# Reordering of the first-chunk Mamba entry schedule, with the gate half's input-projection evacuation made a separate ScalarE step

A Trainium2 kernel in raw Bass, reviewed for correctness before it was run.

## The reference

~~~python
import numpy as np
import jax
import jax.numpy as jnp
def _softmax(x, axis=-1):
    return jax.nn.softmax(x, axis=axis)
def _gelu(x):
    return jax.nn.gelu(x, approximate=True)
def _silu(x):
    return jax.nn.silu(x)
def _sigmoid(x):
    return jax.nn.sigmoid(x)
def _layernorm(x, axis=-1, eps=1e-05):
    m = jnp.mean(x, axis=axis, keepdims=True)
    v = jnp.var(x, axis=axis, keepdims=True)
    return (x - m) / jnp.sqrt(v + eps)
def _scatter_add(tgt, idx, src, axis=0):
    return tgt.at[idx].add(src)
def _segment_sum(src, seg, n):
    return jax.ops.segment_sum(src, seg, n)
kernel_name = 'mk_macaron_d2_jaxref_r8_3be298'
def setup_inputs(seed: int=0):
    np.random.seed(seed)
    _w = jnp.asarray
    def _L0_attn_setup():
        import jax, jax.numpy as jnp
        import numpy as np
        import math
        D_MODEL = 256
        NUM_HEADS = 16
        D_K = D_MODEL // NUM_HEADS
        SEQ_LEN = 256
        BATCH = 2
        def _rope_cache(s):
            half = D_K // 2
            inv_freq = 1.0 / 10000.0 ** (jnp.arange(half, dtype=jnp.float32) / half)
            angles = jnp.arange(s, dtype=jnp.float32)[:, None] * inv_freq[None, :]
            return (jnp.cos(angles), jnp.sin(angles))
        def _apply_rope(x, cos, sin):
            x_even = x[..., 0::2]
            x_odd = x[..., 1::2]
            rot_even = x_even * cos - x_odd * sin
            rot_odd = x_even * sin + x_odd * cos
            return jnp.stack((rot_even, rot_odd), axis=-1).reshape(x.shape)
        key = jax.random.key(seed)
        ks = jax.random.split(key, 9)
        sc = 1.0 / math.sqrt(D_MODEL)
        return {'x': jax.random.normal(ks[0], (BATCH, SEQ_LEN, D_MODEL), jnp.float32), 'Wq': jax.random.normal(ks[1], (D_MODEL, D_MODEL), jnp.float32) * sc, 'bq': jax.random.normal(ks[2], (D_MODEL,), jnp.float32) * 0.01, 'Wk': jax.random.normal(ks[3], (D_MODEL, D_MODEL), jnp.float32) * sc, 'bk': jax.random.normal(ks[4], (D_MODEL,), jnp.float32) * 0.01, 'Wv': jax.random.normal(ks[5], (D_MODEL, D_MODEL), jnp.float32) * sc, 'bv': jax.random.normal(ks[6], (D_MODEL,), jnp.float32) * 0.01, 'Wo': jax.random.normal(ks[7], (D_MODEL, D_MODEL), jnp.float32) * sc, 'bo': jax.random.normal(ks[8], (D_MODEL,), jnp.float32) * 0.01}
    _L0_attn_in = _L0_attn_setup()
    def _L0_ffn_setup():
        import jax, jax.numpy as jnp
        import numpy as np
        D_MODEL = 256
        D_FF = 1024
        def absmean_quant(w):
            scale = jnp.mean(jnp.abs(w))
            mask = (jnp.abs(w) >= scale * 0.7).astype(w.dtype)
            return jnp.sign(w) * mask
        key = jax.random.key(seed)
        k_x, k_w1, k_w2 = jax.random.split(key, 3)
        x = jax.random.normal(k_x, (4, 512, D_MODEL), dtype=jnp.float32)
        w1 = jax.random.normal(k_w1, (D_FF, D_MODEL), dtype=jnp.float32)
        b1 = jnp.zeros((D_FF,), dtype=jnp.float32)
        w2 = jax.random.normal(k_w2, (D_MODEL, D_FF), dtype=jnp.float32)
        b2 = jnp.zeros((D_MODEL,), dtype=jnp.float32)
        return {'x': x, 'w1': w1, 'b1': b1, 'w2': w2, 'b2': b2}
    _L0_ffn_in = _L0_ffn_setup()
    def _L1_attn_setup():
        import jax, jax.numpy as jnp
        import numpy as np
        B, L, DM, DI, DN, DR, DC = (2, 128, 256, 512, 16, 128, 4)
        def _mamba_forward(hidden_states, in_proj_weight, conv1d_weight, x_proj_weight, dt_proj_weight, dt_proj_bias, A_log, D, out_proj_weight):
            b, l, dm = hidden_states.shape
            di, dc = conv1d_weight.shape
            dn = A_log.shape[1]
            dr = dt_proj_weight.shape[1]
            xz = jnp.einsum('bld,ed->ble', hidden_states, in_proj_weight)
            x, z = (xz[..., :di], xz[..., di:])
            xp = jnp.pad(x, ((0, 0), (dc - 1, 0), (0, 0)))
            x_conv = sum((xp[:, w:w + l, :] * conv1d_weight[:, w] for w in range(dc)))
            x_conv = jax.nn.silu(x_conv)
            x_dbl = jnp.einsum('bld,ed->ble', x_conv, x_proj_weight)
            dt_low = x_dbl[..., :dr]
            Bm = x_dbl[..., dr:dr + dn]
            Cm = x_dbl[..., dr + dn:]
            delta = jax.nn.softplus(jnp.einsum('blr,dr->bld', dt_low, dt_proj_weight) + dt_proj_bias)
            A = -jnp.exp(A_log)
            deltaA = jnp.exp(jnp.einsum('bld,dn->lbdn', delta, A))
            dBu = jnp.einsum('bld,bln,bld->lbdn', delta, Bm, x_conv)
            C_t = jnp.transpose(Cm, (1, 0, 2))
            def step(h, inp):
                dA, dbu, c = inp
                h = dA * h + dbu
                y = jnp.einsum('bdn,bn->bd', h, c)
                return (h, y)
            h0 = jnp.zeros((b, di, dn), dtype=x_conv.dtype)
            _, ys = jax.lax.scan(step, h0, (deltaA, dBu, C_t))
            y = jnp.transpose(ys, (1, 0, 2)) + x_conv * D
            y = y * jax.nn.silu(z)
            return jnp.einsum('bld,ed->ble', y, out_proj_weight)
        key = jax.random.key(seed)
        ks = jax.random.split(key, 8)
        hidden_states = jax.random.normal(ks[0], (B, L, DM), dtype=jnp.float32)
        in_proj_weight = jax.random.normal(ks[1], (2 * DI, DM), dtype=jnp.float32) * 0.02
        conv1d_weight = jax.random.normal(ks[2], (DI, DC), dtype=jnp.float32) * 0.2
        x_proj_weight = jax.random.normal(ks[3], (DR + 2 * DN, DI), dtype=jnp.float32) * 0.02
        dt_proj_weight = jax.random.normal(ks[4], (DI, DR), dtype=jnp.float32) * 0.02
        dt_proj_bias = jax.random.normal(ks[5], (DI,), dtype=jnp.float32) * 0.1 - 4.0
        A_log = jnp.log(jnp.broadcast_to(jnp.arange(1, DN + 1, dtype=jnp.float32), (DI, DN)))
        D = jnp.ones((DI,), dtype=jnp.float32)
        out_proj_weight = jax.random.normal(ks[6], (DM, DI), dtype=jnp.float32) * 0.02
        return {'hidden_states': hidden_states, 'in_proj_weight': in_proj_weight, 'conv1d_weight': conv1d_weight, 'x_proj_weight': x_proj_weight, 'dt_proj_weight': dt_proj_weight, 'dt_proj_bias': dt_proj_bias, 'A_log': A_log, 'D': D, 'out_proj_weight': out_proj_weight}
    _L1_attn_in = _L1_attn_setup()
    def _L1_ffn_setup():
        import jax, jax.numpy as jnp
        import numpy as np
        B, S, H = (4, 128, 256)
        E = 16
        K = 2
        I = 128
        N_SHARED = 2
        I_SHARED = I * N_SHARED
        RATIO = 0.1
        EPS = 1e-09
        def _swiglu(x, wg, wu, wd):
            return jax.nn.silu(x @ wg) * (x @ wu) @ wd
        key = jax.random.key(seed)
        ks = jax.random.split(key, 9)
        scale = 0.02
        x = jax.random.normal(ks[0], (B, S, H), dtype=jnp.float32)
        centroids = jax.random.normal(ks[1], (E, H), dtype=jnp.float32)
        gate_bias = jnp.zeros((E,), dtype=jnp.float32)
        wg_s = jax.random.normal(ks[2], (H, I_SHARED), dtype=jnp.float32) * scale
        wu_s = jax.random.normal(ks[3], (H, I_SHARED), dtype=jnp.float32) * scale
        wd_s = jax.random.normal(ks[4], (I_SHARED, H), dtype=jnp.float32) * scale
        wg = jax.random.normal(ks[5], (E, H, I), dtype=jnp.float32) * scale
        wu = jax.random.normal(ks[6], (E, H, I), dtype=jnp.float32) * scale
        wd = jax.random.normal(ks[7], (E, I, H), dtype=jnp.float32) * scale
        return {'x': x, 'centroids': centroids, 'gate_bias': gate_bias, 'wg_s': wg_s, 'wu_s': wu_s, 'wd_s': wd_s, 'wg': wg, 'wu': wu, 'wd': wd}
    _L1_ffn_in = _L1_ffn_setup()
    _d = {'L0_attn_x': _L0_attn_in['x'], 'L0_attn_Wq': _L0_attn_in['Wq'], 'L0_attn_bq': _L0_attn_in['bq'], 'L0_attn_Wk': _L0_attn_in['Wk'], 'L0_attn_bk': _L0_attn_in['bk'], 'L0_attn_Wv': _L0_attn_in['Wv'], 'L0_attn_bv': _L0_attn_in['bv'], 'L0_attn_Wo': _L0_attn_in['Wo'], 'L0_attn_bo': _L0_attn_in['bo'], 'L0_ffn_w1': _L0_ffn_in['w1'], 'L0_ffn_b1': _L0_ffn_in['b1'], 'L0_ffn_w2': _L0_ffn_in['w2'], 'L0_ffn_b2': _L0_ffn_in['b2'], 'L1_attn_in_proj_weight': _L1_attn_in['in_proj_weight'], 'L1_attn_conv1d_weight': _L1_attn_in['conv1d_weight'], 'L1_attn_x_proj_weight': _L1_attn_in['x_proj_weight'], 'L1_attn_dt_proj_weight': _L1_attn_in['dt_proj_weight'], 'L1_attn_dt_proj_bias': _L1_attn_in['dt_proj_bias'], 'L1_attn_A_log': _L1_attn_in['A_log'], 'L1_attn_D': _L1_attn_in['D'], 'L1_attn_out_proj_weight': _L1_attn_in['out_proj_weight'], 'L1_ffn_centroids': _L1_ffn_in['centroids'], 'L1_ffn_gate_bias': _L1_ffn_in['gate_bias'], 'L1_ffn_wg_s': _L1_ffn_in['wg_s'], 'L1_ffn_wu_s': _L1_ffn_in['wu_s'], 'L1_ffn_wd_s': _L1_ffn_in['wd_s'], 'L1_ffn_wg': _L1_ffn_in['wg'], 'L1_ffn_wu': _L1_ffn_in['wu'], 'L1_ffn_wd': _L1_ffn_in['wd']}
    _x0 = _d['L0_attn_x']
    _d['L0_attn_x'] = jax.random.normal(jax.random.fold_in(jax.random.key(seed), 1), (1, 1024, 256), dtype=_x0.dtype)
    del _x0
    return _d
def reference(L0_attn_x, L0_attn_Wq, L0_attn_bq, L0_attn_Wk, L0_attn_bk, L0_attn_Wv, L0_attn_bv, L0_attn_Wo, L0_attn_bo, L0_ffn_w1, L0_ffn_b1, L0_ffn_w2, L0_ffn_b2, L1_attn_in_proj_weight, L1_attn_conv1d_weight, L1_attn_x_proj_weight, L1_attn_dt_proj_weight, L1_attn_dt_proj_bias, L1_attn_A_log, L1_attn_D, L1_attn_out_proj_weight, L1_ffn_centroids, L1_ffn_gate_bias, L1_ffn_wg_s, L1_ffn_wu_s, L1_ffn_wd_s, L1_ffn_wg, L1_ffn_wu, L1_ffn_wd):
    def _L0_attn_ref(x, Wq, bq, Wk, bk, Wv, bv, Wo, bo):
        import jax, jax.numpy as jnp
        import numpy as np
        import math
        D_MODEL = 256
        NUM_HEADS = 16
        D_K = D_MODEL // NUM_HEADS
        SEQ_LEN = 256
        BATCH = 2
        def _rope_cache(s):
            half = D_K // 2
            inv_freq = 1.0 / 10000.0 ** (jnp.arange(half, dtype=jnp.float32) / half)
            angles = jnp.arange(s, dtype=jnp.float32)[:, None] * inv_freq[None, :]
            return (jnp.cos(angles), jnp.sin(angles))
        def _apply_rope(x, cos, sin):
            x_even = x[..., 0::2]
            x_odd = x[..., 1::2]
            rot_even = x_even * cos - x_odd * sin
            rot_odd = x_even * sin + x_odd * cos
            return jnp.stack((rot_even, rot_odd), axis=-1).reshape(x.shape)
        b, s, d = x.shape
        def proj(W, bias):
            y = jnp.einsum('bsd,ed->bse', x, W) + bias
            return y.reshape(b, s, NUM_HEADS, D_K).transpose(0, 2, 1, 3)
        Q, K, V = (proj(Wq, bq), proj(Wk, bk), proj(Wv, bv))
        cos, sin = _rope_cache(s)
        Q = _apply_rope(Q, cos, sin)
        K = _apply_rope(K, cos, sin)
        scores = jnp.einsum('bhqd,bhkd->bhqk', Q, K) * (1.0 / math.sqrt(D_K))
        causal = jnp.tril(jnp.ones((s, s), bool))
        scores = jnp.where(causal[None, None], scores, -jnp.inf)
        probs = jax.nn.softmax(scores, axis=-1)
        att = jnp.einsum('bhqk,bhkd->bhqd', probs, V)
        att = att.transpose(0, 2, 1, 3).reshape(b, s, d)
        return jnp.einsum('bsd,ed->bse', att, Wo) + bo
    def _L0_ffn_ref(x, w1, b1, w2, b2):
        import jax, jax.numpy as jnp
        import numpy as np
        D_MODEL = 256
        D_FF = 1024
        def absmean_quant(w):
            scale = jnp.mean(jnp.abs(w))
            mask = (jnp.abs(w) >= scale * 0.7).astype(w.dtype)
            return jnp.sign(w) * mask
        w1_q = absmean_quant(w1)
        w2_q = absmean_quant(w2)
        h = jnp.einsum('bsd,fd->bsf', x, w1_q) + b1
        h = jax.nn.gelu(h, approximate=False)
        out = jnp.einsum('bsf,df->bsd', h, w2_q) + b2
        return out
    def _L1_attn_ref(hidden_states, in_proj_weight, conv1d_weight, x_proj_weight, dt_proj_weight, dt_proj_bias, A_log, D, out_proj_weight):
        import jax, jax.numpy as jnp
        import numpy as np
        B, L, DM, DI, DN, DR, DC = (2, 128, 256, 512, 16, 128, 4)
        def _mamba_forward(hidden_states, in_proj_weight, conv1d_weight, x_proj_weight, dt_proj_weight, dt_proj_bias, A_log, D, out_proj_weight):
            b, l, dm = hidden_states.shape
            di, dc = conv1d_weight.shape
            dn = A_log.shape[1]
            dr = dt_proj_weight.shape[1]
            xz = jnp.einsum('bld,ed->ble', hidden_states, in_proj_weight)
            x, z = (xz[..., :di], xz[..., di:])
            xp = jnp.pad(x, ((0, 0), (dc - 1, 0), (0, 0)))
            x_conv = sum((xp[:, w:w + l, :] * conv1d_weight[:, w] for w in range(dc)))
            x_conv = jax.nn.silu(x_conv)
            x_dbl = jnp.einsum('bld,ed->ble', x_conv, x_proj_weight)
            dt_low = x_dbl[..., :dr]
            Bm = x_dbl[..., dr:dr + dn]
            Cm = x_dbl[..., dr + dn:]
            delta = jax.nn.softplus(jnp.einsum('blr,dr->bld', dt_low, dt_proj_weight) + dt_proj_bias)
            A = -jnp.exp(A_log)
            deltaA = jnp.exp(jnp.einsum('bld,dn->lbdn', delta, A))
            dBu = jnp.einsum('bld,bln,bld->lbdn', delta, Bm, x_conv)
            C_t = jnp.transpose(Cm, (1, 0, 2))
            def step(h, inp):
                dA, dbu, c = inp
                h = dA * h + dbu
                y = jnp.einsum('bdn,bn->bd', h, c)
                return (h, y)
            h0 = jnp.zeros((b, di, dn), dtype=x_conv.dtype)
            _, ys = jax.lax.scan(step, h0, (deltaA, dBu, C_t))
            y = jnp.transpose(ys, (1, 0, 2)) + x_conv * D
            y = y * jax.nn.silu(z)
            return jnp.einsum('bld,ed->ble', y, out_proj_weight)
        return _mamba_forward(hidden_states, in_proj_weight, conv1d_weight, x_proj_weight, dt_proj_weight, dt_proj_bias, A_log, D, out_proj_weight)
    def _L1_ffn_ref(x, centroids, gate_bias, wg_s, wu_s, wd_s, wg, wu, wd):
        import jax, jax.numpy as jnp
        import numpy as np
        B, S, H = (4, 128, 256)
        E = 16
        K = 2
        I = 128
        N_SHARED = 2
        I_SHARED = I * N_SHARED
        RATIO = 0.1
        EPS = 1e-09
        def _swiglu(x, wg, wu, wd):
            return jax.nn.silu(x @ wg) * (x @ wu) @ wd
        shared = _swiglu(x, wg_s, wu_s, wd_s) * RATIO
        affinity = jax.nn.sigmoid(jnp.einsum('bsh,eh->bse', x, centroids))
        biased = affinity + gate_bias
        _, top_idx = jax.lax.top_k(biased, K)
        top_aff = jnp.take_along_axis(affinity, top_idx, axis=-1)
        weights = top_aff / (top_aff.sum(-1, keepdims=True) + EPS)
        mask = (jax.nn.one_hot(top_idx, E, dtype=x.dtype) * weights[..., None]).sum(-2)
        routed = jnp.zeros_like(x)
        for e in range(E):
            routed = routed + mask[..., e:e + 1] * _swiglu(x, wg[e], wu[e], wd[e])
        return shared + routed
    x = L0_attn_x
    x = x + 0.5 * _L0_ffn_ref(_layernorm(x, axis=-1), L0_ffn_w1, L0_ffn_b1, L0_ffn_w2, L0_ffn_b2)
    x = x + _L0_attn_ref(_layernorm(x, axis=-1), L0_attn_Wq, L0_attn_bq, L0_attn_Wk, L0_attn_bk, L0_attn_Wv, L0_attn_bv, L0_attn_Wo, L0_attn_bo)
    x = x + 0.5 * _L0_ffn_ref(_layernorm(x, axis=-1), L0_ffn_w1, L0_ffn_b1, L0_ffn_w2, L0_ffn_b2)
    x = x + 0.5 * _L1_ffn_ref(_layernorm(x, axis=-1), L1_ffn_centroids, L1_ffn_gate_bias, L1_ffn_wg_s, L1_ffn_wu_s, L1_ffn_wd_s, L1_ffn_wg, L1_ffn_wu, L1_ffn_wd)
    x = x + _L1_attn_ref(_layernorm(x, axis=-1), L1_attn_in_proj_weight, L1_attn_conv1d_weight, L1_attn_x_proj_weight, L1_attn_dt_proj_weight, L1_attn_dt_proj_bias, L1_attn_A_log, L1_attn_D, L1_attn_out_proj_weight)
    x = x + 0.5 * _L1_ffn_ref(_layernorm(x, axis=-1), L1_ffn_centroids, L1_ffn_gate_bias, L1_ffn_wg_s, L1_ffn_wu_s, L1_ffn_wd_s, L1_ffn_wg, L1_ffn_wu, L1_ffn_wd)
    return x
_drawn_inputs = setup_inputs
def setup_inputs(seed=0):
    import zlib
    import numpy as np
    out = dict(_drawn_inputs(seed))
    spreads = {'L0_ffn_b1': (0.0, 0.1),
     'L0_ffn_b2': (0.0, 0.1),
     'L1_attn_D': (1.0, 0.2),
     'L1_ffn_gate_bias': (0.0, 0.1)}
    factors = {}
    for name, (base, spread) in spreads.items():
        noise = np.random.default_rng([zlib.crc32(name.encode()), seed]).standard_normal(out[name].shape)
        drawn = base * np.exp(spread * noise) if base else spread * noise
        out[name] = jnp.asarray(drawn.astype(out[name].dtype))
    for name, factor in factors.items():
        out[name] = (out[name] * factor).astype(out[name].dtype)
    return out
~~~

## The kernel before

This version read memory that it had not written, or went out of bounds:

~~~text
RuntimeError: Attempt to read data for sbuf tensor RB (id: 20) accessed memory that's potentially conflicting with
  - RBF (line 343, 
~~~

Parts that the change does not touch are left out, as marked.

~~~python
from contextlib import ExitStack
import numpy as np
import concourse.bass as bass
from concourse import mybir
F = mybir.dt.float32
R = mybir.dt.float32r
BF = mybir.dt.bfloat16
U32 = mybir.dt.uint32
ALU = mybir.AluOpType
ACT = mybir.ActivationFunctionType
AX = mybir.AxisListType.X
P = 128
S = 1024
D = 256
NT = S // P
CH = 512
NCH = S // CH
TC = CH // P
FF = 1024
NH = 16
DI = 512
DN = 16
NE = 16
EPS = 1e-5
NB = (2 * S + NE * (P - 1)) // P
WB = 4
RW = D + 4
NROW = 1 + 2 * S + NB * P
CONST = {}
# ... lines 30 to 34 left out
NCONST = _at
# ... lines 36 to 111 left out
LAG = 2
def heads_steps(ch, g):
    nk = ch * TC + TC
    for kt in range(nk + LAG):
# ... lines 116 to 121 left out
        if kt >= LAG:
            if kt == LAG and (ch or g):
                yield [("fin", *((ch, g - 1) if g else (0, 3)))]
            if ch and g == 0 and kt == LAG + 1:
# ... lines 126 to 190 left out
    needs = {}
    for k in groups:
        needs["sc", *k, 0, 0] = [("mtt", *k)]
    for u in range(2):
        needs["pj", 1, "q", u] = [later[-1][1][0]]
        needs["rp2", 1, "q", u] = [("sc", 0, 2 * u + 1, TC - 1, 3)]
        needs["diag", 1, 2 * u, 0] = [("rp2", 1, "q", u)]
    for g in range(4):
        needs["mzero", 1, g] = [("sc", 0, g, TC - 1, 3)]
        needs["diag", 1, g, 0] = needs.get(("diag", 1, g, 0), []) + [("mzero", 1, g)]
    yield from by_time([heads, *zeros, *asks, later, maxima], needs)
    yield [("fin", 1, 3)]
    yield [("attT", 1)]
    for i in range(TC):
        yield [("oproj", 1, i)]
PAIRS = [(b, min(NB, b + 2)) for b in range(0, NB, 2)]
GROUPS = [(a, min(NB, a + WB)) for a in range(0, NB, WB)]
MW = [("in", 0, 1536), ("in", 1536, 2048), ("xp", 0, 768), ("dt", 0, 512), ("outw", 0, 1024)]
def moe_steps(u):
    s = 3 + 2 * u
    yield [("mld", u)]
    yield [("route", u, 0)]
    stat0, stat1, rstd, nrm0, nrm1, tr, xn0, xn1 = norm_steps(s, 1)
    yield stat0 + stat1 + rstd + nrm0 + nrm1
    yield [("top", u, 0)] + tr + xn0 + xn1
    yield [("route", u, 1), ("top", u, 1), ("rank", u), ("wsp", u)]
    yield [("sgu", u, 0, 0), ("pos", u), ("scat", u), ("wts", u)]
    yield [("sgu", u, 0, 1), ("smid", u, 0, 0), ("sgu", u, 1, 0), ("smid", u, 0, 1), ("sdn", u, 0, 0)]
    yield [("sgu", u, 1, 1), ("smid", u, 1, 0), ("sdn", u, 0, 1), ("smid", u, 1, 1), ("sdn", u, 1, 0), ("sdn", u, 1, 1)]
    yield [("sadd", u), ("fetch", u, 0), ("fetch", u, 1)]
    aside = iter([[x] for k in range(len(MW)) for x in (("mwl", k), ("mws", k))]) if u == 0 else iter(())
    n = len(PAIRS)
    for i in range(n + 3):
        if i < n:
            yield [("e1", u, i)]
            b = PAIRS[i][1]
            gi = (b - 1) // WB
            if i % 2 == 0:
                yield [("ids", u, gi)]
            if (b % WB == 0 or b == NB) and gi + 2 < len(GROUPS):
                yield [("fetch", u, gi + 2)]
        if 0 <= i - 1 < n:
            yield [("e2", u, i - 1)]
        if 0 <= i - 2 < n:
            yield [("e3", u, i - 2)]
        if 0 <= i - 3 < n:
            yield [("e4", u, i - 3), ("back", u, i - 3)]
        yield next(aside, [])
    after = norm_steps(4, 0)
    for h in range(NT // 2):
        yield [("yload", u, h)]
    for t in range(NT):
        yield [("comb", u, t)]
        if u == 0 and t >= TC:
            yield next(after)
    if u == 0:
        yield from after
        yield from norm_steps(4, 1)
def use(step, out, parts=1):
    return [[step + ((v,) if parts > 1 else ())] for v in range(parts)] + [[out]]
def dt_side(ch):
    side = [[[("xc2", ch, m)]] for m in range(4)]
    side += [use(("xdt", ch), ("dts", ch), 3), use(("xbc", ch), ("bct", ch), 3), use(("trb", ch), ("btx", ch))]
    for m in range(4):
        side += [use(("dt", ch, m), ("dta", ch, m)), [[("dte", ch, m)]]]
    side += [[[("dtl", ch)] + [("du", ch, m) for m in range(4)]]]
    return side + [use(("tru", ch, i), ("dut", ch, i)) for i in range(TC)]
def leave_side():
    side = [use(("mo", 0, i), ("mox", 0, i), 3) for i in range(TC)]
    for seg in norm_steps(5, 0):
        side.append([[x] for x in seg] if seg[0][0] == "tr1" else [seg])
    return side
def enter_alone():
    def conv(ch, h, *taps):
        return [("conv", ch, h, w) for w in taps]
    def proj(ch, *tiles):
        return [("in", ch, m) for m in tiles]
    yield proj(0, 0, 1) + conv(0, 0, 0) + proj(0, 2) + conv(0, 0, 1) + proj(0, 3) + conv(0, 0, 2) + proj(0, 4) + conv(0, 0, 3)
    yield proj(0, 5) + [("silu", 0, 0)] + conv(0, 1, 0) + proj(0, 6) + conv(0, 1, 1, 2) + proj(0, 7) + conv(0, 1, 3)
    yield [("xc2", 0, 0), ("xc2", 0, 1), ("silu", 0, 1)] + proj(1, 0, 1, 2, 3) + [("xc2", 0, 2), ("xc2", 0, 3)]
    yield conv(1, 0, 0) + conv(1, 1, 0) + [("xdt", 0, v) for v in range(3)] + [("dts", 0)] + proj(1, 4) + conv(1, 0, 1)
    for m in range(4):
        yield [("dt", 0, m), ("dta", 0, m)]
    yield [("xbc", 0, v) for v in range(3)] + conv(1, 0, 2) + [("dte", 0, 0), ("dte", 0, 1)] + conv(1, 0, 3)
    yield [("bct", 0), ("dte", 0, 2), ("dte", 0, 3), ("trb", 0)] + conv(1, 1, 1) + [("btx", 0), ("spB", 0, 1), ("spC", 0, 0), ("dtl", 0), ("dg", 0, 0)]
    yield conv(1, 1, 2) + [("du", 0, 0)] + proj(1, 5, 6) + [("stB", 0, 1), ("stC", 0, 0), ("tru", 0, 0), ("du", 0, 1)] + conv(1, 1, 3)
    yield [("silu", 1, 0)] + proj(1, 7) + [("silu", 1, 1), ("du", 0, 2), ("du", 0, 3)]
    for i in range(4):
        yield ([("tru", 0, i)] if i else []) + [("dut", 0, i)]
UNITS = [(2 * p + j, m) for p in range(DN // 2) for m in range(4) for j in range(2)]
GIVE, SUM, KEEP = 1, 3, 3
def state_steps(sides):
    sides = [list(s) for s in sides]
    units = [(ch, n, m) for ch in range(NCH) for n, m in UNITS]
    pairs = [(ch, n) for ch in range(NCH) for n in range(0, DN, 2)]
    held = []
    out = [("bringC", 0, 1)]
    n_units = len(units)
    for k in range(n_units + SUM + 4):
        u = k % 8
        side = sides[0] or (sides[1] if k >= len(UNITS) + 8 else [])
        if k < n_units:
            ch, n, m = units[k]
            out += [("ea", ch, n, m), ("bm" if n % 2 else "pb", ch, n, m), ("scan", ch, n, m)]
            if k // 8 + 1 < len(pairs):
                c2, up = pairs[k // 8 + 1]
                out += {0: [("spB", c2, up + 1)], 1: [("stB", c2, up + 1)], 4: [("dg", c2, up)],
                        5: [("spC", c2, up)], 6: [("stC", c2, up)]}.get(u, [])
        if 0 <= k - GIVE < n_units:
            out.append(("cm", *units[k - GIVE]))
        if 0 <= k - KEEP < len(UNITS):
            out.append(("keep", *units[k - KEEP]))
        if k > 8 and u == 1 and k < n_units:
            out.append(("bringC", *units[k][:2]))
        if 0 <= k - SUM < n_units:
            out.append(("ya", *units[k - SUM]))
        for late, x in ((SUM + 1, "gate"), (SUM + 2, "ghi"), (SUM + 3, "glo")):
            if 0 <= k - late < n_units and units[k - late][1] == DN - 1:
                out.append((x, units[k - late][0], units[k - late][2]))
        if held:
            out += held.pop(0)
        elif side and (len(side[0]) == 1 or u == 1 or (len(side[0]) == 2 and u in (2, 3, 6))):
            held = list(side.pop(0))
            out += held.pop(0)
        yield out
        out = []
    for last in held:
        yield last
    assert not any(sides)
def mamba_steps():
    yield [("An",)]
    yield from enter_alone()
    yield from state_steps((dt_side(1), leave_side()))
    yield [("wld",), ("mol",)]
def steps():
    stat0, stat1, rstd, nrm0, nrm1, tr, xn0, xn1 = (seg[0] for seg in norm_steps(0, 0))
    out = [("load",), ("abs", 0), stat0, stat1, ("sum", 0), rstd, ("cut", 0), ("abs", 1), nrm0, nrm1, tr, ("quant", 0), xn0, xn1,
           ("sum", 1), ("cut", 1), ("quant", 1), ("const",)]
    for part in (ffn_steps(0), attention_steps(), [[("late",)]], ffn_steps(1), moe_steps(0), mamba_steps(), moe_steps(1)):
        for seg in part:
            out += seg
    return out + [("out",)]
def build(nc, d):
    plan = steps()
    args = {}
    for name, *key in plan:
        args.setdefault(name, []).append(tuple(key))
    def of(name, *more):
        return [k + (m,) for k in args[name] for m in more] if more else args[name]
    ctx = ExitStack()
    with ctx:
        def sb(name, shape, dt):
            return ctx.enter_context(nc.sbuf_tensor(name, shape, dt))
        def sig(name, keys, step=1):
            return Sig(ctx.enter_context(nc.semaphore(name)), keys, step)
        def own(name):
            return Own(ctx.enter_context(nc.semaphore(name)))
        pe, act, dve, pool, sp = nc.tensor, nc.scalar, nc.vector, nc.gpsimd, nc.sync
        PS = ctx.enter_context(nc.psum_tensor("PS", [P, 8, 512], F))
        X = sb("X", [P, NT, D], F)
        C = sb("C", [P, NCONST], F)
        BC16 = sb("BC16", [P, 2 * P], BF)
        W1Q = sb("W1Q", [P, 2, FF], R)
        W2Q = sb("W2Q", [P, 8, D], R)
        with nc.sbuf_tensor("XN", [P, 2, 2, NCH, CH], R) as XN:
            pass
        XNF = sb("XNF", [P, 2, 2, NCH, CH], F)
        HOT = sb("HOT", [P, 32], R)
        NEG = sb("NEG", [P, 128], R)
        TRI = sb("TRI", [P, 2 * P], BF)
        SM = sb("SM", [P, 320], F)
        early = ExitStack()
        NRA, NFA = 22528, 17792
        RA = early.enter_context(nc.sbuf_tensor("RA", [P, NRA], R))
        FA = early.enter_context(nc.sbuf_tensor("FA", [P, NFA], F))
        GX = [nc.dram_tensor(f"GX{u}", [NB * P, RW], F, kind="Internal").ap() for u in range(2)]
        GY = nc.dram_tensor("GY", [NROW, D], F, kind="Internal").ap()
# ... lines 368 to 399 left out
        nrm = sig("s_nrm", of("nrm"))
        trs = sig("s_tr", [(q[1], q[2], k) for q in plan if q[0] in ("tr", "tr1") for k in (q[3:] or range(2))])
        xhi = sig("s_xn_hi", of("xn"))
        xno = sig("s_xn", of("xn"))
# ... lines 404 to 436 left out
        oxd = sig("s_att_x", of("oproj"))
        pair_uses = [x for x in plan if x[0] in ("pj", "vj", "diag", "off", "mtt", "attT") or x == ("tr", 1, 1)]
        pair_no = {x: i for i, x in enumerate(pair_uses)}
        red = sig("s_max_part", [x[1:] + (x[0],) for x in plan if x[0] in ("diag", "off")])
# ... lines 441 to 485 left out
        cv0 = sig("s_conv_first", [(m,) for m in range(4)])
        cvd = sig("s_conv", [(ch, 2 * h + v) for ch, h in of("silu") for v in range(2)])
        sld = sig("s_silu", [(ch, 2 * h + v) for ch, h in of("silu") for v in range(2)])
        xcd = sig("s_xc2", of("xc2"))
        xdd, xbd2 = (sig(n_, [x[1:2] for x in plan if x[0] == w and x[2] == 2]) for n_, w in (("s_xdt", "xdt"), ("s_xbc", "xbc")))
        dth, dtl = sig("s_dt_hi", of("dts")), sig("s_dt_lo", of("dts"))
        bch, bcl = sig("s_bc_hi", of("bct")), sig("s_bc_lo", of("bct"))
        dtm = sig("s_dt", of("dt"))
        dab, drl = sig("s_dt_abs", of("dta")), sig("s_dt_relu", [(m,) for m in range(4)])
        dln = sig("s_dt_ln", of("dtl", 0, 1, 2, 3))
        dud = sig("s_du", [(x[1:] if x[0] == "du" else ("turned", x[2])) for x in plan if x[0] == "du" or x[:2] == ("dut", 0)])
        spb, stb = sig("s_bspread", of("spB")), sig("s_bstore", of("stB"))
        trb, btc, btd = sig("s_b_tr", of("trb")), sig("s_b_copy", of("btx")), sig("s_b_turned", of("btx"))
        tru, dut = sig("s_du_tr", of("tru")), sig("s_du_turned", [k for k in of("dut") if k[0]])
        dgd = sig("s_diag", of("dg")[1:])
        spc, stc = sig("s_cspread_even", of("spC")), sig("s_cstore", of("stC"))
        brc = sig("s_cspread_odd", of("bringC"))
        ead, scd = sig("s_ea", of("ea")), sig("s_scan", of("scan"))
# ... lines 504 to 532 left out
        V = FA[:, 0:4096].rearrange("p (t n) -> p t n", t=8)
        rope = [FA[:, 4096 + i * S:4096 + i * S + S] for i in range(2)]
        ra, fa = Area(RA[:, 6144:], NRA - 6144), Area(FA[:, 6144:], NFA - 3072 - 6144)
        KT = ra.take(8 * S).rearrange("p (j n) -> p j n", j=8)
        QT = ra.take(8 * CH).rearrange("p (j n) -> p j n", j=8)
        stage = [[ra.take(CH) for _ in range(2)] for _ in range(2)]
        MT = [ra.take(CH) for _ in range(2)]
        Mhl = ra.take(TC * 8).rearrange("p (t n) -> p t n", t=TC)
        Mh, Ml = (Mhl.rearrange("p t (r s j) -> p t r s j", r=2, s=2)[:, :, :, s_, :] for s_ in range(2))
        PT = [fa.take(CH) for _ in range(12)]
# ... lines 543 to 555 left out
        WE = sb("WE", [P, NE * 768], F)
        with nc.sbuf_tensor("RB", [P, NRA2], R) as RB:
            pass
        RBF = sb("RBF", [P, NRA2], F)
        FB = sb("FB", [P, NFA2], F)
# ... lines 561 to 573 left out
        WS = [[ra.take(768) for _ in range(2)] for _ in range(2)]
        HS = [[ra.take(CH) for _ in range(2)] for _ in range(3)]
# ... lines 576 to 605 left out
        MWO = {}
# ... lines 607 to 611 left out
        DT = [ra.take(CH) for _ in range(2)]
# ... lines 613 to 628 left out
        BT = [inw.take(TC * 16).rearrange("p (t n) -> p t n", t=TC) for _ in range(NCH)]
        DUT0 = xrs[0].rearrange("p m n -> p (m n)")[:, 0:TC * CH].rearrange("p (t n) -> p t n", t=TC)
        DUT = [[xrs[0].rearrange("p m n -> p (m n)")[:, i * CH:i * CH + CH] for i in range(TC)],
# ... lines 632 to 750 left out
        def tensor_program():
# ... lines 752 to 779 left out
            for x, *a in plan:
# ... lines 781 to 786 left out
                elif x == "tr":
# ... lines 788 to 793 left out
                    elif (s, ch) in ((4, 0), (4, 1), (3, 1), (5, 1)):
                        out = [bank(4 + 2 * (ch or s == 3)), bank(5 + 2 * (ch or s == 3))]
                    else:
                        out = [bank(6), bank(7)]
# ... lines 798 to 904 left out
                elif x == "pv":
                    ch, g, kt = a
                    c0 = max(0, (kt - ch * TC) * P)
                    if kt == 0 and (ch or g):
                        pe.wait_ge(*rwd.at(*((ch, g - 1) if g else (0, 3))))
                    if kt % 2 == 0 and g == 0:
# ... lines 911 to 934 left out
                elif x == "oproj":
                    ch, i = a
                    bk = claim_ring((x, ch, i))
                    AT = [XN[:, s_, :, ch, :] for s_ in range(2)]
                    A = [[v[:, k, i * P:i * P + P] for v in AT] for k in range(2)]
# ... lines 940 to 1050 left out
                elif x == "in":
# ... lines 1052 to 1060 left out
                    group(bank(k % 4), [q for kk_ in range(2) for q in three([w[:, kk_, m * P:m * P + P] for w in W3], xn(kk_, ch))]).then_inc(*ind.inc(ch, m))
                elif x in ("xdt", "xbc"):
                    ch, v = a
                    if v == 0:
                        if x == "xdt" and ch == 0:
                            pe.wait_ge(*mws.at(4))
                            pe.wait_ge(*xno.at(4, 1, 1))
                        claim7(x, ch)
                        pe.wait_ge(*xcd.at(ch, 3))
                    c0, n = (0, P) if x == "xdt" else (P, 64)
                    t = group(bank7(x, ch)[0:n, :], [q for k in range(4) for q in three([w[:, k, c0:c0 + n] for w in X3], [w[:, k, :] for w in XC2])][4 * v:4 * v + 4],
                              start=v == 0, stop=v == 2)
                    if v == 2:
                        t.then_inc(*(xdd if x == "xdt" else xbd2).inc(ch))
                elif x == "dt":
                    ch, m = a
                    bk = claim7(x, ch, m)
                    if m == 0:
                        pe.wait_ge(*dtl.at(ch))
                    group(bk, three([w[:, m, :] for w in D3], DT)).then_inc(*dtm.inc(ch, m))
                elif x == "trb":
                    ch, = a
                    bk = claim7(x, ch)
                    pe.wait_ge(*bcl.at(ch))
                    for i in range(TC):
                        t = turn_over(bk[:, i * P:i * P + P], BCs[ch][:, i * P:i * P + P].bitcast(F))
                    t.then_inc(*trb.inc(ch))
                elif x == "tru":
                    ch, i = a
                    bk = claim7(x, ch, i)
# ... lines 1091 to 1097 left out
                    for v, (m, j) in enumerate(tiles):
                        t = turn_over(bk[:, v * P:v * P + P], uu[ch][:, m, j * P:j * P + P])
                    t.then_inc(*tru.inc(ch, i))
                elif x in ("spB", "spC"):
                    ch, n = a
                    h = n if x == "spB" else 16 + n
                    pe.matmul(claim7(x, ch, n), HOT[:, h:h + 1].broadcast_to([P, P]), BCs[ch], start=True, stop=True).then_inc(*(spb if x == "spB" else spc).inc(ch, n))
                elif x == "bringC":
                    ch, n = a
# ... lines 1107 to 1113 left out
                elif x == "pb":
                    ch, n, m = a
                    k = scd.no[ch, n, m] - 1
                    if n == m == 0:
                        pe.wait_ge(*(dut.at(ch, TC - 1) if ch else dud.at("turned", TC - 1)))
                    if m == 0:
                        pe.wait_ge(*(dgd.at(ch, n) if ch or n else bmd.at("diag")))
                    if k > 1:
                        pe.wait_ge(*scd.at(*of("scan")[k - 2]))
                    dg = diag[of("dg").index((ch, n)) % 3]
                    for i in range(TC):
                        t = pe.matmul(bank(4 + k % 2)[:, i * P:i * P + P], DUT[ch][i][:, m * P:m * P + P], dg[:, i * P:i * P + P], start=True, stop=True)
                    t.then_inc(*pbd.inc(ch, n, m))
                elif x == "ya":
# ... lines 1128 to 1146 left out
                elif x == "mol":
# ... lines 1148 to 1150 left out
                    for k in range(4):
                        pe.wait_ge(*gtl.at(1, k))
                        for i in range(TC):
                            t = group(bank(4 + i)[:, 0:D], three([v[:, k, i * P:i * P + P] for v in XC2], [w[:, k, :] for w in P3]), start=k == 0, stop=k == 3)
                            if k == 3:
                                t.then_inc(*mol.inc(i))
        after7 = {"spB": ("stB", stb), "spC": ("stC", stc), "mo": ("mox", mox), "tr1": ("xn", xno), "xdt": ("dts", dtl), "xbc": ("bct", bcl),
                  "dt": ("dta", dab), "trb": ("btx", btc), "tru": ("dut", dut)}
        fills = [x[:-1] if x[0] in ("xdt", "xbc", "mo") else x for x in plan if x[0] in after7 and (x[0] not in ("xdt", "xbc", "mo") or x[-1] == 0)]
        early7 = [x for x in fills if x[1] == 0 and (x[0] in ("xdt", "xbc", "dt", "trb", "tru") or x in (("spB", 0, 1), ("spC", 0, 0)))]
        ring7 = [x for x in fills if x not in early7 and x[0] not in ("xn",)]
        def bank7(*here):
            return bank(4 + early7.index(here) % 4) if here in early7 else bank(7)
        def emptied(use, here):
# ... lines 1165 to 1167 left out
            if key[0] == 0 and name == "dt":
                pe.wait_ge(*drl.at(key[1]))
            elif key[0] == 0 and name == "tru":
                pe.wait_ge(*dud.at("turned", key[1]))
            else:
# ... lines 1173 to 1184 left out
        def scalar_program():
            for x, *a in plan:
# ... lines 1187 to 1191 left out
                elif x == "xn":
                    s, ch, k = a
                    src = bank(7) if (s, ch) == (5, 0) else pair("tr", 1, 1)[:, k, :] if (s, ch) == (1, 1) else \
                        bank(4 + 2 * (ch or s == 3) + k) if s > 2 and (s, ch) != (3, 0) else bank(6 + k)
                    act.wait_ge(*trs.at(s, ch, k))
                    act.activation(XN[:, 0, k, ch, :], src, ACT.Copy).then_inc(*xhi.inc(s, ch, k))
# ... lines 1198 to 1201 left out
                        act.wait_ge(*hsp.at(u, ch, f - 4))
                    elif ch:
                        act.wait_ge(*hsp.at(u, 0, f + 4))
                    if u == ch == f == 0:
                        act.wait_ge(*ldc.at())
                    act.activation(hs[u][f % 4], bank(4 + f % 2), ACT.Gelu, bias=cst("b1")[:, f:f + 1]).then_inc(*gel.inc(u, ch, f))
                elif x == "wq":
                    act.wait_ge(*qld.at())
                    act.activation(Wall[0], wst, ACT.Copy).then_inc(*awh.inc())
                elif x == "rp2":
                    k = rph.no[tuple(a)] - 1
                    act.wait_ge(*rpq.at(*a))
                    if k > 1:
                        o_ch, *o = of("rp2")[k - 2]
                        act.wait_ge(*plc[tuple(o)].at(o_ch))
                    act.activation(stage[k % 2][0], sets[k % 2][2], ACT.Copy).then_inc(*rph.inc(*a))
                elif x == "mtt":
                    ch, g = a
                    act.wait_ge(*mtr.at(ch, g))
                    if ch or g > 1:
                        act.wait_ge(*mpl[g % 2].at(*((ch, g - 2) if g > 1 else (0, g + 2))))
                    act.activation(MT[g % 2][0:8, :], pair(x, ch, g)[0:8, 0, :], ACT.Copy).then_inc(*mtc.inc(ch, g))
                elif x == "sc":
                    ch, g, kt, hh = a
                    c0 = max(0, (kt - ch * TC) * P)
                    n = exd.no[ch, g, kt, hh] - 1
                    act.wait_ge(*scs.at(*a))
                    if n > 11 and hh == 0:
                        act.wait_ge(*pvd.at(*of("sc")[n - 12][:3]))
                    act.activation(PT[n % 12][:, c0:], bank(ring_bank[(x, *a)])[:, c0:], ACT.Exp, scale=0.25).then_inc(*exd.inc(*a))
                elif x == "raw":
                    ch, g = a
                    act.wait_ge(*pvd.at(ch, g, ch * TC + TC - 1))
                    if ch or g:
                        act.wait_ge(*fnt.at(*((ch, g - 1) if g else (0, 3))))
                    act.activation(raw, bank(7), ACT.Copy).then_inc(*rwd.inc(ch, g))
                elif x == "attT":
                    ch, = a
                    bk = pair(x, ch)
                    act.wait_ge(*att_t.at(ch))
                    act.activation(XN[:, 0, :, ch, :], bk, ACT.Copy).then_inc(*ath.inc(ch))
                elif x == "route":
                    u, ch = a
                    act.wait_ge(*rtd.at(x, u, ch))
                    act.activation(affT[ch], bank(ch)[0:16, :], ACT.Sigmoid).then_inc(*sgm.inc(u, ch))
                elif x == "wsp":
                    u, = a
                    for n in range(2):
                        act.wait_ge(*lds[n].at(u))
                        act.activation(WS[n][0], sws[n], ACT.Copy).then_inc(*wsh.inc(u, n))
                elif x == "sgu":
                    u, n, ch = a
                    k0 = 2 * n + ch
                    act.wait_ge(*sgu.at(u, n, ch, "g"))
                    act.activation(bufs[k0 % 2], bank(2 * (k0 % 2)), ACT.Silu).then_inc(*ssl.inc(u, n, ch))
                elif x == "e1":
                    u, pi = a
                    w = (PAIRS[pi][1] - PAIRS[pi][0]) * D
                    act.wait_ge(*e1t.at(u, pi))
                    if pi > 1:
                        act.wait_ge(*e2m.at(u, pi - 2))
                    act.activation(xts[pi % 2][:, 0:w], bank(4 * (pi % 2))[:, 0:w], ACT.Copy).then_inc(*e1c.inc(u, pi))
                elif x == "e2":
                    u, pi = a
                    nn = PAIRS[pi][1] - PAIRS[pi][0]
                    b3 = bank(4 * (pi % 2) + 1).rearrange("p (u g n) -> p u g n", u=2, g=2)
                    act.wait_ge(*e2m.at(u, pi))
                    act.activation(sg[pi % 2].rearrange("p (u n) -> p u n", u=2)[:, 0:nn, :], b3[:, 0:nn, 0, :], ACT.Silu).then_inc(*e2s.inc(u, pi))
                elif x == "e4" and a[1] % 2:
                    u, pi = a
                    w = (PAIRS[pi][1] - PAIRS[pi][0]) * D
                    act.wait_ge(*e4m.at(u, pi))
                    if pi > 3:
                        act.wait_ge(*bck[pi % 2].at(u, PAIRS[pi - 4][1] - 1))
                    elif u:
                        act.wait_ge(*cmb.at(0, NT - 1))
                    act.activation(yout[pi % 4][:, 0:w], bank(4 * (pi % 2) + 3)[:, 0:w], ACT.Copy).then_inc(*e4e[1].inc(u, pi))
                elif x == "An":
                    act.activation(An, cst("Alog"), ACT.Exp).then_inc(*a_own.inc())
                    exp_own["An"] = a_own.at()
                elif x == "in":
                    ch, m = a
                    act.wait_ge(*ind.at(ch, m))
                    bk = bank((ind.no[ch, m] - 1) % 4)
                    if m < 4:
                        if m == 0:
                            act.wait_ge(*pre.at(ch))
                        act.activation(xrs[ch][:, m, 3:515], bk, ACT.Copy).then_inc(*ine.inc(ch, m))
                    else:
                        act.activation(sz[ch][:, m - 4, :], bk, ACT.Silu).then_inc(*ine.inc(ch, m))
                elif x == "conv" and a[0] == 1 and a[2] == 0:
                    act.wait_ge(*pre.at(1))
                    for m in (2 * a[1], 2 * a[1] + 1):
                        act.wait_ge(*ine.at(1, m))
                        act.activation(xc[1][:, m, :], xrs[1][:, m, 0:512], ACT.Identity, scale=cw[:, 4 * m:4 * m + 1]).then_inc(*cv0.inc(m))
                elif x == "silu":
                    ch, h = a
                    for m in (2 * h, 2 * h + 1):
                        act.wait_ge(*cvd.at(ch, m))
                        act.activation(xc[ch][:, m, :], xc[ch][:, m, :], ACT.Silu).then_inc(*sld.inc(ch, m))
                elif x == "dts":
                    ch, = a
                    act.wait_ge(*xdd.at(ch))
                    act.activation(DT[0], bank7("xdt", ch), ACT.Copy).then_inc(*dth.inc(ch))
                elif x == "bct":
                    ch, = a
                    act.wait_ge(*xbd2.at(ch))
                    act.activation(BCs[ch][0:64, :], bank7("xbc", ch)[0:64, :], ACT.Copy).then_inc(*bch.inc(ch))
                elif x == "dta":
                    ch, m = a
                    b = cst("dtb")[:, m:m + 1]
                    act.wait_ge(*dtm.at(ch, m))
                    t = act.activation(dl[ch][:, m, :], bank7("dt", ch, m), ACT.Abs, bias=b)
                    if ch:
                        t = act.activation(uu[ch][:, m, :], bank7("dt", ch, m), ACT.Relu, bias=b)
                    t.then_inc(*dab.inc(ch, m))
                elif x == "btx":
                    ch, = a
                    act.wait_ge(*trb.at(ch))
                    act.activation(BTh, bank7("trb", ch).rearrange("p (t n) -> p t n", t=TC)[:, :, 0:64], ACT.Copy).then_inc(*btc.inc(ch))
                elif x == "dut" and a[0] == 1:
                    ch, i = a
                    act.wait_ge(*tru.at(ch, i))
                    act.activation(DUT[ch][i], bank7("tru", ch, i), ACT.Copy).then_inc(*dut.inc(ch, i))
                elif x == "dte":
                    ch, m = a
                    act.wait_ge(*dab.at(ch, m))
                    act.activation(dl[ch][:, m, :], dl[ch][:, m, :], ACT.Exp, scale=-1.0).then_inc(*a_own.inc())
                    exp_own[ch, m] = a_own.at()
                elif x == "dtl":
                    ch, = a
                    for m in range(4):
                        act.wait_ge(*exp_own[ch, m])
                        act.activation(dl[ch][:, m, :], dl[ch][:, m, :], ACT.Ln, bias=1.0).then_inc(*dln.inc(ch, m))
                elif x == "stB":
                    ch, n = a
                    k = stb.no[ch, n] - 1
                    act.wait_ge(*spb.at(ch, n))
                    if k > 1:
                        act.wait_ge(*bmd.at(*of("stB")[k - 2], 3))
                    act.activation(bs[k % 2], bank7("spB", ch, n), ACT.Copy).then_inc(*stb.inc(ch, n))
                elif x == "stC":
                    ch, n = a
                    k = stc.no[ch, n] - 1
                    act.wait_ge(*spc.at(ch, n))
                    if k > 1:
                        act.wait_ge(*cma.at(*of("stC")[k - 2], 3))
                    act.activation(Cs[k % 2], bank7("spC", ch, n), ACT.Copy).then_inc(*stc.inc(ch, n))
                elif x == "dg" and a != [0, 0]:
                    ch, n = a
                    k = dgd.no[ch, n]
                    if n == 0:
                        act.wait_ge(*btd.at(ch))
                    if k > 2:
                        act.wait_ge(*pbd.at(*of("dg")[k - 3], 3))
                    for i in range(TC):
                        t = act.activation(diag[k % 3][:, i * P:i * P + P], ident, ACT.Identity, scale=BT[ch][:, i, n:n + 1])
                    t.then_inc(*dgd.inc(ch, n))
                elif x == "ea":
                    ch, n, m = a
                    k = ead.no[ch, n, m] - 1
                    if n == 0:
# ... lines 1364 to 1385 left out
        def vector_program():
# ... lines 1387 to 1390 left out
            for x, *a in plan:
# ... lines 1392 to 1402 left out
                elif x == "quant":
                    i, = a
                    Q = (W1Q, W2Q)[i]
# ... lines 1406 to 1446 left out
                elif x == "xn":
                    s, ch, k = a
                    src = bank(7) if (s, ch) == (5, 0) else pair("tr", 1, 1)[:, k, :] if (s, ch) == (1, 1) else \
                        bank(4 + 2 * (ch or s == 3) + k) if s > 2 and (s, ch) != (3, 0) else bank(6 + k)
                    dve.wait_ge(*xhi.at(s, ch, k))
                    dve.tensor_tensor(XN[:, 1, k, ch, :], src, XN[:, 0, k, ch, :].bitcast(F), ALU.subtract).then_inc(*xno.inc(s, ch, k))
# ... lines 1453 to 1516 left out
                elif x == "mx":
                    ch, g = a
                    if ch == 0:
                        dve.wait_ge(*mn_own)
                    if ch or g:
                        dve.wait_ge(*mtr.at(*((ch, g - 1) if g else (0, 3))))
                    dve.wait_ge(*last_max)
# ... lines 1524 to 1702 left out
                elif x == "in":
                    ch, m = a
                    if m == 0:
# ... lines 1706 to 1708 left out
                        else:
                            dve.memset(xrs[0][:, :, 0:3], 0.0).then_inc(*pre.inc(0))
                elif x == "conv" and (a[0] == 0 or a[2]):
                    ch, h, w = a
                    xr = xrs[ch]
# ... lines 1714 to 1736 left out
                elif x == "dta" and a[0] == 0:
                    _, m = a
                    dve.wait_ge(*dab.at(0, m))
                    dve.tensor_scalar(uu[0][:, m, :], bank7("dt", 0, m), cst("dtb")[:, m:m + 1], 0.0, ALU.add, ALU.max).then_inc(*drl.inc(m))
                elif x == "dts":
                    ch, = a
                    dve.wait_ge(*dth.at(ch))
                    dve.tensor_tensor(DT[1], bank7("xdt", ch), DT[0].bitcast(F), ALU.subtract).then_inc(*dtl.inc(ch))
                elif x == "bct":
                    ch, = a
                    bc = BCs[ch]
                    dve.memset(bc[64:128, :].bitcast(F), 0.0)
                    dve.wait_ge(*bch.at(ch))
                    dve.tensor_tensor(bc[32:64, :], bank7("xbc", ch)[32:64, :], bc[32:64, :].bitcast(F), ALU.subtract).then_inc(*bcl.inc(ch))
                elif x == "btx":
                    ch, = a
                    dve.wait_ge(*btc.at(ch))
                    dve.tensor_tensor(BT[ch], BTh[:, :, 0:16], BTh[:, :, 32:48], ALU.add).then_inc(*btd.inc(ch))
                elif x == "du":
                    ch, m = a
                    v, u = dl[ch][:, m, :], uu[ch][:, m, :]
# ... lines 1758 to 1762 left out
                    dve.tensor_tensor(u, v, xc[ch][:, m, :], ALU.mult).then_inc(*dud.inc(ch, m))
                elif x == "dut" and a[0] == 0:
                    _, i = a
                    dve.wait_ge(*tru.at(0, i))
                    dve.tensor_copy(DUT0[:, :, i * P:i * P + P], bank7("tru", 0, i).rearrange("p (t n) -> p t n", t=TC)).then_inc(*dud.inc("turned", i))
                elif x == "scan":
                    ch, n, m = a
# ... lines 1770 to 1821 left out
        def gpsimd_program():
            for x, *a in plan:
# ... lines 1824 to 1895 left out
                elif x == "back":
# ... lines 1897 to 1902 left out
                    for b in range(b0, b1):
                        pool.indirect_dma_start(GY, bass.IndirectOffsetOnAxis(ap=ids[:, b:b + 1], axis=0), yout[pi % 4][:, (b - b0) * D:(b - b0) * D + D], None).then_inc(*bck[pi % 2].inc(u, b))
                elif x == "dg" and a == [0, 0]:
                    pool.wait_ge(*btd.at(0))
                    for i in range(TC):
# ... lines 1908 to 1933 left out
def layout(i):
# ... lines 1935 to 1948 left out
    rope = np.concatenate([np.tile(np.repeat(np.concatenate([a_, b_], axis=1).T, 4, axis=0), (2, 1)) for a_, b_ in ((cos, cos), (-sin, sin))], axis=1)
# ... lines 1950 to 1991 left out
def kernel(**inputs):
# ... lines 1993 to 1997 left out
    for k, v in arrays.items():
        d[k[3:]] = nc.dram_tensor(k, v.shape, mybir.dt.from_np(v.dtype), kind="ExternalInput").ap()
    d["out"] = nc.dram_tensor("out", (P, NT, D), F, kind="ExternalOutput").ap()
# ... lines 2001 to 2005 left out
~~~

## The change

The change regroups the steps that lead into the state scan. All second-chunk input projections are issued before the B/C projection and before the small per-chunk tiles that follow it. The ScalarE evacuation of the gate tiles, m = 4 to 7 of chunk 1, becomes its own `inz` step. TensorE can then run ahead while ScalarE finishes the Exp and Ln work and takes the Silu evacuations together. The `du`, `tru` and `dut` steps are interleaved so that transposes start as each product is ready.

~~~diff
--- before.py
+++ after.py
@@ -267,17 +267,15 @@
         return [("in", ch, m) for m in tiles]
     yield proj(0, 0, 1) + conv(0, 0, 0) + proj(0, 2) + conv(0, 0, 1) + proj(0, 3) + conv(0, 0, 2) + proj(0, 4) + conv(0, 0, 3)
     yield proj(0, 5) + [("silu", 0, 0)] + conv(0, 1, 0) + proj(0, 6) + conv(0, 1, 1, 2) + proj(0, 7) + conv(0, 1, 3)
     yield [("xc2", 0, 0), ("xc2", 0, 1), ("silu", 0, 1)] + proj(1, 0, 1, 2, 3) + [("xc2", 0, 2), ("xc2", 0, 3)]
-    yield conv(1, 0, 0) + conv(1, 1, 0) + [("xdt", 0, v) for v in range(3)] + [("dts", 0)] + proj(1, 4) + conv(1, 0, 1)
+    yield conv(1, 0, 0) + conv(1, 1, 0) + [("xdt", 0, v) for v in range(3)] + [("dts", 0)] + proj(1, 4) + [("inz", 4)] + conv(1, 0, 1)
     for m in range(4):
         yield [("dt", 0, m), ("dta", 0, m)]
-    yield [("xbc", 0, v) for v in range(3)] + conv(1, 0, 2) + [("dte", 0, 0), ("dte", 0, 1)] + conv(1, 0, 3)
-    yield [("bct", 0), ("dte", 0, 2), ("dte", 0, 3), ("trb", 0)] + conv(1, 1, 1) + [("btx", 0), ("spB", 0, 1), ("spC", 0, 0), ("dtl", 0), ("dg", 0, 0)]
-    yield conv(1, 1, 2) + [("du", 0, 0)] + proj(1, 5, 6) + [("stB", 0, 1), ("stC", 0, 0), ("tru", 0, 0), ("du", 0, 1)] + conv(1, 1, 3)
-    yield [("silu", 1, 0)] + proj(1, 7) + [("silu", 1, 1), ("du", 0, 2), ("du", 0, 3)]
-    for i in range(4):
-        yield ([("tru", 0, i)] if i else []) + [("dut", 0, i)]
+    yield proj(1, 5, 6, 7) + conv(1, 0, 2) + [("dte", 0, m) for m in range(4)] + conv(1, 0, 3)
+    yield [("xbc", 0, v) for v in range(3)] + conv(1, 1, 1, 2, 3) + [("dtl", 0), ("bct", 0), ("trb", 0), ("spB", 0, 1), ("spC", 0, 0)]
+    yield [("inz", m) for m in (5, 6, 7)] + [("du", 0, 0), ("tru", 0, 0), ("du", 0, 1), ("btx", 0), ("tru", 0, 1), ("stB", 0, 1), ("stC", 0, 0), ("dg", 0, 0)]
+    yield [("silu", 1, 0), ("silu", 1, 1), ("du", 0, 2), ("dut", 0, 0), ("tru", 0, 2), ("du", 0, 3), ("dut", 0, 1), ("tru", 0, 3), ("dut", 0, 2), ("dut", 0, 3)]
 UNITS = [(2 * p + j, m) for p in range(DN // 2) for m in range(4) for j in range(2)]
 GIVE, SUM, KEEP = 1, 3, 3
 def state_steps(sides):
     sides = [list(s) for s in sides]
@@ -1278,10 +1276,10 @@
                     act.activation(yout[pi % 4][:, 0:w], bank(4 * (pi % 2) + 3)[:, 0:w], ACT.Copy).then_inc(*e4e[1].inc(u, pi))
                 elif x == "An":
                     act.activation(An, cst("Alog"), ACT.Exp).then_inc(*a_own.inc())
                     exp_own["An"] = a_own.at()
-                elif x == "in":
-                    ch, m = a
+                elif x == "inz" or x == "in" and (a[0] == 0 or a[1] < 4):
+                    ch, m = a if x == "in" else (1, *a)
                     act.wait_ge(*ind.at(ch, m))
                     bk = bank((ind.no[ch, m] - 1) % 4)
                     if m < 4:
                         if m == 0:
~~~

## The check

The check is the build for the chip, then a run in the instruction-level simulator with its race detector on. The run must end, and the outputs must be finite and agree with the reference within bounds. The ways it can end:

A. it passes
B. a data race: two accesses to the same memory (SBUF, PSUM or DRAM) that nothing orders, a PSUM bank conflict among them
C. a semaphore race: a wait that different increments can meet, or an increment or clear that is not ordered with a wait and can change what the wait sees
D. deadlock or hang: instructions wait on each other for ever, whether the build finds the cycle, the simulator stops, or the run times out
E. NaN or inf turns up in an output or on the way
F. wrong values: finite, but they differ from the reference by more than the check allows
G. a read of memory that was never written or still holds another tile's data, or an access out of bounds
H. the build refuses the kernel: no space, an operand or instruction that the hardware rules do not allow, or a check of the builder such as low-precision accumulation
I. the chip stops the program with an error

## The review, before the run

**Reused memory.** The earlier failure was a read of `RB` over bytes owned by `RBF`. `BT` comes from `inw.take(...)`, is unbitcast fp32, and by its name reuses the input-projection weight area. The old plan put `("btx", 0)` before `proj(1, 5, 6)` and `proj(1, 7)`, so `W3` could be read after `BT` had replaced it.

The new TensorE order is xdt, in(1,4), dt0–3, in(1,5–7), xbc, trb, spB, spC, tru0–3.
- `BTh` waits for `trb`, `BT` for `btc`, and `dg(0,0)` for `btd`.
- `stB` and `stC` wait for `spb` and `spc`.

All of these follow in(1,7) through TensorE order, which closes the old read if `inw` holds only such tiles.

**Least trusted place.** The allocation lines are not shown. `dl[0]`, `uu[0]` and `xc[1]` are written before in(1,7), so they must lie outside the weight area. The `bct` line `dve.memset(bc[64:128, :].bitcast(F), 0.0)` has no wait before it. It is safe only if `BCs` is not in `W3`. `BCs` is float32r and is read through `.bitcast(F)`, so it does not look like an fp32 `inw` tile such as `BT`. Its location is inferred.

**Banks 0–3.** `ind` numbers (1,0)–(1,7) as 8–15 counting from zero, so (1,4)–(1,7) land in banks 0–3. Their previous occupants (1,0)–(1,3) are still evacuated by the `in` branch in the third yield. TensorE therefore does not need `inz` to issue 5, 6 and 7. All `inz` steps precede the state loop on ScalarE, as the old evacuations did.

**Signal order.** `of("in")` still gives (1,0)…(1,7). ScalarE increments `ine` for 0–3, then `inz` 4, then 5, 6, 7, which is the same order and sixteen increments over both chunks. `a if x == "in" else (1, *a)` unpacks correctly. `in` with chunk 1 and m ≥ 4 now falls through on ScalarE, so nothing is evacuated twice.

`cvd` follows `silu` order: conv(1,0,3) precedes conv(1,1,3). `dud` is built from the plan and incremented only by VectorE: du0, du1, du2, turned0, du3, turned1–3.

**Early bank rotation.** The fill order is unchanged:

- xdt, dt0–3: banks 4, 5, 6, 7, 4
- xbc, trb, spB, spC: banks 5, 6, 7, 4
- tru0–3: banks 5, 6, 7, 4

The waits four fills back are `dtl`, `drl` 0–3, `bcl`, `btc`, `stb` and `stc`. The transpose evacuations still precede the first `pb`, which waits for `dud.at("turned", TC - 1)`.

**Deadlock.** tru0 needs `bcl` and, in the elided lines, presumably du0. tru1 needs `btc`, which ScalarE `btx` gives after trb. tru2 needs `stb`, and tru3 needs `stc`. VectorE runs bct, du0, du1, btx, du2, dut0, du3, dut1. Its dut0 wait needs only tru0, and tru3 then gets du3. ScalarE runs dte, dtl, bct, inz, btx, stB, stC, silu. Its `bct` wait needs xbc, which needs drl(0) and earlier work. No cycle appears.

**In-place buffers.** `dte` waits for `dab`, and `dtl` waits for each `exp_own`; all four `dte` steps now come first. `DUT0` reuses `xrs[0]` after the chunk 0 convolutions on the same engine. du and dut each keep their own VectorE order.

**PSUM.** ScalarE and VectorE read the dt and xbc banks in turn through `dab` and `bch`. The Trainium skill's page "PSUM — Partial Sum Buffer" states that two engines on one bank and quadrant collide, reads included. These handovers respect that.

**Numerics.** Operands, accumulation groups and formulas are unchanged. Waits on `bringC` and `ya` are not visible, but they use keyed signals and the fills keep their order.

The remaining doubt is hidden aliasing and code after the point where the old run stopped.

A 0.68, B 0.09, C 0.01, D 0.03, E 0.01, F 0.04, G 0.12, H 0.01, I 0.01

Forecast: A

## The result

The version passed the check. It also gave the right result on a Trainium2 chip.

## Why

**What the failure fixes.** The version before stopped on a read of `RB` whose bytes `RBF` may own. The change alters only the order of the entry steps and adds `inz`. So the offending read must be one whose place against a write changed.

The likely reads are the weight reads of the last three chunk 1 projections, taken from `w[:, kk_, m * P:m * P + P] for w in W3`. In the old plan `proj(1, 5, 6)` and `proj(1, 7)` came after `("btx", 0)`, which writes `BT`. That tile is cut by `inw.take(TC * 16)`, so it probably lies in the spent weight area.

**What orders it now.** TensorE runs in(1,4), dt0 to dt3, in(1,5) to in(1,7), xbc, trb, spB, spC, then tru0 to tru3.
- `BT` is written after `dve.wait_ge(*btc.at(ch))`. `btc` comes from ScalarE after `act.wait_ge(*trb.at(ch))`, and trb stands behind in(1,7) on TensorE.
- Pool's `dg` waits for `btd`, and `stB` and `stC` wait for `spb` and `spc`, which also stand behind in(1,7).

The Trainium skill's page "TensorE: Matmul & The Clock Gate" says that matmuls start and complete in program order. A signal from trb therefore covers the earlier projections. Moving `proj(1, 5, 6, 7)` together with their `inz` steps back behind `btx` would probably restore the old conflict (not run in this version).

**Banks 0 to 3.** The chunk 1 projections are numbers 8 to 15, counting from zero, so tiles 4 to 7 land in banks 0 to 3. Those banks held tiles 0 to 3, which the plain `in` branch empties in the third yield. TensorE can thus finish tiles 5 to 7 with no help from `inz`.

The ring size matters. With two banks, in(1,7) would need `inz` 5. On ScalarE, `inz` 5 stands behind `bct`, `bct` waits for xbc, and on TensorE xbc stands behind in(1,7). That would be a cycle (not run).

**Counts.** The condition `x == "inz" or x == "in" and (a[0] == 0 or a[1] < 4)` sends each chunk 1 gate tile to ScalarE once. `ine` rises sixteen times, in the order of `of("in")`. Without the condition, the plan would ask ScalarE to evacuate those tiles twice (not run).

**Banks 4 to 7.** `early7` holds thirteen fills in the same order as before. tru0 to tru3 take banks 5, 6, 7 and 4, last used by xbc, trb, spB and spC. Those are released by `bcl`, `btc`, `stb` and `stc`. None of these four releases needs a later transpose:
- On VectorE, `bct`, du0, du1 and `btx` precede dut0.
- On ScalarE, `bct`, the three `inz`, `btx`, `stB` and `stC` follow one another, and none waits for a tru.

The first `pb` reuses bank 4. It waits for `dud.at("turned", TC - 1)`, the last of VectorE's four copies.

**Key order.** `dud` takes its keys from the plan and is raised only by VectorE. The new interleaving du0, du1, du2, turned 0, du3, turned 1 to 3 therefore stays consistent by construction.

**Not settled.** The error text is cut off, so it does not name the reading instruction. `Cs` or `BTh` could have been the overwriting tile instead of `BT`, since their writes moved behind in(1,7) too. `dve.memset(bc[64:128, :].bitcast(F), 0.0)` has no wait printed before it that covers in(1,7). The pass shows that this is harmless here, but not whether layout or an omitted wait makes it so.

## On a chip

A simulator pass leaves open how real engine timing treats the handovers in banks 4 to 7, where ScalarE and VectorE read the same bank in turn. By the Trainium skill's page "PSUM — Partial Sum Buffer", overlapping reads of one bank and quadrant by two engines raise an error and mostly return wrong data. The stated chip run came out right, and the code orders the two readers through `dth`, `dab` and `bch`.

## The review in hindsight

The forecast was right. The deciding step was to write out TensorE's new order and see that the writers it lists follow in(1,7): "All of these follow in(1,7) through TensorE order". It then closed two ways in which the move could have hung, with the bank count ("in banks 0–3") and the release list four fills back.

The review kept its main inference conditional: "which closes the old read if `inw` holds only such tiles". It also named the unguarded `dve.memset(bc[64:128, :].bitcast(F), 0.0)` as a remaining risk. Both were fair, because the allocation lines are not printed.

A small gap is that it took in-order completion on TensorE for granted. A signal from trb covers in(1,7) only because of that.

## What to carry to other kernels

When scratch tiles reuse the bytes of spent weights, list the last reader of the weights on each engine that reads them and check that every writer of the new tiles is ordered after the completion of that reader, directly or through a later instruction whose completion covers it, such as a later matmul when the reader is a matmul. When an evacuation is split off and delayed, count the banks of the ring: the producer may run ahead only as far as earlier evacuations have freed banks, or a cycle can form. Also check that every key of the signal is still raised once and in the declared order.
